# A change to a kernel

A Trainium2 kernel in raw Bass. Each change is traced through the code before it is run; then its result is given, and at the end why.

## The inputs

The reference program's inputs, by name, type and shape:

~~~text
L0_attn_encodings: float32 [1, 4096, 256]
L0_attn_attn_W: float32 [256, 768]
L0_attn_attn_b: float32 [768]
L0_attn_out_W: float32 [256, 256]
L0_attn_out_b: float32 [256]
L0_ffn_gate_w: float32 [256, 64]
L0_ffn_shared_gate_w: float32 [256, 1]
L0_ffn_shared_gate_up_w: float32 [256, 1024]
L0_ffn_shared_down_w: float32 [512, 256]
L0_ffn_expert_gate_up_w: float32 [64, 256, 256]
L0_ffn_expert_down_w: float32 [64, 128, 256]
L0_c: float32 [1, 256]
L0_wmod: float32 [256, 1536]
L1_attn_W_qkv: float32 [16, 256, 48]
L1_attn_W_out: float32 [16, 16, 256]
L1_ffn_gate_w: float32 [12, 256]
L1_ffn_expert_bias: float32 [12]
L1_ffn_w1: float32 [8, 512, 256]
L1_ffn_w2: float32 [8, 256, 512]
L1_c: float32 [1, 256]
L1_wmod: float32 [256, 1536]
~~~

## The kernel

This version passes the check below. Parts that the changes do not touch are left out, as marked.

~~~python
import concourse.bass as bass
import numpy as np
from concourse import mybir
from contextlib import ExitStack
F32 = mybir.dt.float32
BF16 = mybir.dt.bfloat16
I32 = mybir.dt.int32
U32 = mybir.dt.uint32
ALU = mybir.AluOpType
ACT = mybir.ActivationFunctionType
AX = mybir.AxisListType
P = 128
T = 4096
D = 256
KD = D // P
NT = T // P
CH = 512
NC = T // CH
TPC = CH // P
H = 16
HS = D // H
EPS = 1e-5
MASKED = -1e30
PARTS = 3
PAIRS = [(0, 0), (1, 0), (2, 0), (0, 1), (1, 1), (0, 2)]
SR = len(PAIRS) * HS
# ... lines 27 to 33 stand in the diff
IS = 512
ROW0 = D + E0
E1, EZ, F1 = 8, 4, 512
ET = E1 + EZ
class Env:
    pass
def new_sem(nc, e, name):
    e.sems.append(e.layer.enter_context(nc.semaphore(name)))
    return e.sems[-1]
def recycle_semaphores(nc, e):
    with nc.Block() as block:
        @block.sync
        def _(sp):
            for s in e.sems:
                sp.sem_clear(s)
    e.layer.close()
    e.sems = []
def settle(eng):
    eng.nop(nofuse=True)
def flat(ap):
    return ap.rearrange("p o d -> p (o d)")
def setup(nc, e, a):
    with ExitStack() as ctx:
        def sb(name, shape, dt=F32):
            return ctx.enter_context(nc.sbuf_tensor(name, shape, dt))
        def sem(name):
            return new_sem(nc, e, name)
# ... lines 61 to 68 left out
        rows = ctx.enter_context(nc.psum_tensor("rows", [P, 10, D], F32))
# ... lines 70 to 73 left out
        step = sem("setup_step")
        NS = 11
        with nc.Block() as block:
            @block.sync
            def _(sp):
# ... lines 79 to 91 left out
                for c in range(NC):
                    sp.dma_start(e.X[:, c * TPC:(c + 1) * TPC, :], xv[c]).then_inc(x_loaded, 16)
                sp.wait_ge(x_loaded, 16 * NC)
            @block.gpsimd
            def _(pool):
# ... lines 97 to 101 left out
                nc.gpsimd.memset(e.sum4[:, :], 0.0).then_inc(pool_step, 1)
# ... lines 103 to 109 left out
                for g in range(4):
                    pool.wait_ge(pool_step, 6 + g)
                    nc.gpsimd.affine_select(out=e.sum4[:, :], in_=e.sum4[:, :], compare_op=ALU.not_equal, fill=1.0,
                                            base=-VC * g, pattern=[[-1, VC]], channel_multiplier=1).then_inc(pool_step, 1)
                pool.wait_ge(const_made, 3)
                pool.wait_ge(pool_step, 10)
                nc.gpsimd.tensor_copy(e.ident_b[:, :], e.ident[:, :]).then_inc(const_made, 1)
# ... lines 117 to 121 left out
            def _(dve):
                n = [0]
                def link(ins):
                    n[0] += 1
                    ins.then_inc(step, 1)
                    dve.wait_ge(step, n[0])
                dve.wait_ge(silu_done, 1)
                dve.wait_ge(pool_step, 5)
                for l in range(2):
                    for k in range(KD):
                        nc.vector.tensor_scalar(c_rep[:, l, k, :], e.ones[:, :], c_silu[:, l, k:k + 1], None, ALU.mult).then_inc(rep_done, 1)
                dve.wait_ge(mod_done, 1)
                nc.vector.tensor_scalar(e.bias_qk[:, 0:KD], e.bias_qk[:, 0:KD], HS ** -0.5, None, ALU.mult)
# ... lines 135 to 139 left out
                nc.vector.tensor_copy(e.row_sb0[:, :], rows[:, 2, :])
                nc.vector.tensor_scalar(e.row_cb0[:, :], rows[:, 3, :], 1.0, None, ALU.add)
                nc.vector.tensor_copy(e.row_sb1[:, :], rows[:, 6, :])
                nc.vector.tensor_scalar(e.row_cb1[:, :], rows[:, 7, :], 1.0, None, ALU.add)
                for src, dst in ((0, e.row_ga0), (1, e.row_gb0), (4, e.row_ga1), (5, e.row_gb1)):
                    link(nc.vector.tensor_scalar(guard[:, 1, :], rows[:, src, :], 0.0, 2.0, ALU.is_ge, ALU.mult))
                    link(nc.vector.tensor_scalar(guard[:, 1, :], guard[:, 1, :], 1.0, None, ALU.subtract))
                    link(nc.vector.tensor_tensor(guard[:, 0, :], guard[:, 1, :], rows[:, src, :], ALU.mult))
                    link(nc.vector.tensor_scalar(guard[:, 0, :], guard[:, 0, :], 0.25, None, ALU.max))
                    link(nc.vector.tensor_tensor(dst[:, :], guard[:, 0, :], guard[:, 1, :], ALU.mult))
                link(nc.vector.tensor_tensor(e.row_ga1[:, :], e.row_ga1[:, :], rows[:, 8, :], ALU.mult))
                for k in range(KD):
                    nc.vector.tensor_tensor(e.w_out0[:, k, :], w_out0_raw[:, k, :], e.row_ga0[:, :], ALU.mult)
                link(nc.vector.tensor_tensor(e.b_out0[:, :], b_out0_raw[:, :], e.row_ga0[0:1, :], ALU.mult))
            @block.tensor
            def _(pe):
# ... lines 156 to 165 left out
                for j, (l, w) in enumerate(((0, 2), (0, 5), (0, 3), (0, 4), (1, 2), (1, 5), (1, 3), (1, 4))):
                    for k in range(KD):
                        nc.tensor.matmul(rows[:, j, :], c_rep[:, l, k, :], wmod[:, l, k, w * D:(w + 1) * D],
                                         start=(k == 0), stop=(k == KD - 1))
                for k in range(KD):
                    last = nc.tensor.matmul(rows[:, 8, :], e.ones[:, :], w_out1[:, k, :], start=(k == 0), stop=(k == KD - 1))
                last.then_inc(mod_done, 1)
def norm_stats(nc, e, dve, tag, step, stats_ready, root_done, src):
    n = 0
    for t in range(NT):
        nc.vector.bn_stats(e.bn6[:, t, :], src(t)).then_inc(step, 1)
    n += NT
    dve.wait_ge(step, n)
    for t in range(NT):
        nc.vector.bn_aggr(e.mv[:, t, :], e.bn6[:, t, :]).then_inc(step, 1)
    n += NT
    dve.wait_ge(step, n)
    nc.vector.tensor_scalar(e.var[:, :], e.mv[:, :, 1], EPS, None, ALU.add).then_inc(stats_ready, 1)
    dve.wait_ge(root_done, 1)
    nc.vector.reciprocal(e.rstd[:, :], e.root[:, :]).then_inc(step, 1)
    dve.wait_ge(step, n + 1)
    nc.vector.tensor_tensor(e.newt[:, :], e.rstd[:, :], e.rstd[:, :], ALU.mult).then_inc(step, 1)
    dve.wait_ge(step, n + 2)
    nc.vector.tensor_tensor(e.newt[:, :], e.newt[:, :], e.var[:, :], ALU.mult).then_inc(step, 1)
    dve.wait_ge(step, n + 3)
    nc.vector.tensor_scalar(e.newt[:, :], e.newt[:, :], -0.5, 1.5, ALU.mult, ALU.add).then_inc(step, 1)
    dve.wait_ge(step, n + 4)
    nc.vector.tensor_tensor(e.rstd[:, :], e.rstd[:, :], e.newt[:, :], ALU.mult).then_inc(step, 1)
    dve.wait_ge(step, n + 5)
    return n + 5
def project(nc, e, l, w_qkv, bias_v):
    with ExitStack() as ctx:
        def sb(name, shape, dt=F32):
            return ctx.enter_context(nc.sbuf_tensor(f"{name}{l}", shape, dt))
        def ps(name, shape):
            return ctx.enter_context(nc.psum_tensor(f"{name}{l}", shape, F32))
# ... lines 202 to 209 left out
        part = sb("part", [P, 2, PARTS, CH], BF16)
# ... lines 211 to 213 left out
        w_loaded, step, stats_ready, root_done = sem("w_loaded"), sem("step"), sem("stats"), sem("root")
# ... lines 215 to 221 left out
        with nc.Block() as block:
            @block.sync
            def _(sp):
                sp.dma_start(w[:, :, :, :], w_qkv.rearrange("(k p) s n -> p s k n", p=P)).then_inc(w_loaded, 16)
                if bias_v is not None:
                    sp.dma_start(bv[:, :], bias_v.to_broadcast([P, D])).then_inc(w_loaded, 16)
                def body(i):
                    for u in range(2):
                        for m in range(M):
# ... lines 231 to 235 left out
                            sp.dma_start(dst[:, g * P:(g + 1) * P, bass.ds(i * 2 * CH + u * CH, CH)].rearrange("s r t -> r s t"),
# ... lines 237 to 242 left out
            def _(dve):
                if bias_v is None:
                    nc.vector.memset(bv[:, :], 0.0).then_inc(step, 1)
                    dve.wait_ge(step, 1)
                norm_stats(nc, e, dve, l, sem("norm_step"), stats_ready, root_done, lambda t: e.X[:, t, :])
                if bias_v is not None:
                    dve.wait_ge(w_loaded, 32)
                def normalise(i, u):
                    for t in range(TPC):
                        tile = i * 2 * TPC + u * TPC + t
                        nc.vector.tensor_scalar(xn[:, u, t, :], flat(e.X[:, bass.ds(tile, 1), :]),
                                                e.mv[:, bass.ds(tile, 1), 0], e.rstd[:, bass.ds(tile, 1)],
                                                ALU.subtract, ALU.mult).then_inc(xn_ready, 1)
                def rests(i, u, m):
                    dve.wait_ge(first_ready, i * 2 * M + u * M + m + 1)
                    nc.vector.tensor_tensor(rest[:, m % 2, :], t32[:, m % 2, :], part[:, m % 2, 0, :], ALU.subtract).then_inc(rest_ready, 1)
                with dve.Fori(0, NC // 2, 1) as i:
                    for u in range(2):
                        normalise(i, u)
                        for m in range(M):
                            rests(i, u, m)
                        for q in range(TPC // 2):
                            dve.wait_ge(v_ready, i * 2 * 2 + u * 2 + q + 1)
                            for r in range(2):
                                tile = i * 2 * TPC + u * TPC + q * 2 + r
                                nc.vector.tensor_tensor(
                                    e.V[:, :, bass.ds(tile, 1), :].rearrange("p h o c -> p h (o c)"),
# ... lines 270 to 272 left out
            def _(act):
                act.wait_ge(stats_ready, 1)
                nc.scalar.activation(e.root[:, :], e.var[:, :], ACT.Sqrt).then_inc(root_done, 1)
                with act.Fori(0, NC // 2, 1) as i:
                    for u in range(2):
# ... lines 278 to 281 left out
                        for m in range(M):
                            n = i * 2 * M + u * M + m
                            act.wait_ge(qk_ready, n + 1)
                            scale = HS ** -0.5 if m < KD else 1.0
# ... lines 286 to 288 left out
                            else:
                                nc.scalar.activation(t32[:, m % 2, :], qk[:, m % 2, :], ACT.Copy, scale=scale).then_inc(t32_ready, 1)
                            act.wait_ge(t32_ready, n + 1)
                            act.wait_ge(stored[m % 2], (i * M + u * (M // 2) + m // 2) * 16)
                            nc.scalar.activation(part[:, m % 2, 0, :], t32[:, m % 2, :], ACT.Copy).then_inc(first_ready, 1)
                            act.wait_ge(rest_ready, n + 1)
                            nc.scalar.activation(part[:, m % 2, 1, :], rest[:, m % 2, :], ACT.Copy).then_inc(second_ready, 1)
            @block.gpsimd
            def _(pool):
                with pool.Fori(0, NC // 2, 1) as i:
                    for u in range(2):
                        for m in range(M):
                            pool.wait_ge(second_ready, i * 2 * M + u * M + m + 1)
                            nc.gpsimd.tensor_tensor(part[:, m % 2, 2, :], rest[:, m % 2, :], part[:, m % 2, 1, :],
                                                    ALU.subtract).then_inc(third_ready, 1)
            @block.tensor
            def _(pe):
                pe.wait_ge(w_loaded, 16 if bias_v is None else 32)
                with pe.Fori(0, NC // 2, 1) as i:
                    for u in range(2):
                        for k in range(KD):
                            pe.wait_ge(xn_ready, i * 2 * TPC + (u + 1) * TPC)
                            pe.wait_ge(hT_ready, i * 2 * KD + u * KD)
                            for t in range(TPC):
                                last = nc.tensor.transpose(tp[:, k, t * P:(t + 1) * P], xn[:, u, t, k * P:(k + 1) * P], e.ident[:, :])
                            last.then_inc(tp_ready, 1)
                        pe.wait_ge(hT_ready, i * 2 * KD + (u + 1) * KD)
                        for m in range(M):
# ... lines 317 to 320 left out
                            for k in range(KD):
                                last = nc.tensor.matmul(qk[:, m % 2, :], w[:, m // KD, k, (m % KD) * P:(m % KD + 1) * P],
                                                        hT[:, u, k, :], start=(k == 0), stop=(k == KD - 1))
                            last.then_inc(qk_ready, 1)
                        for q in range(TPC // 2):
                            pe.wait_ge(v_taken, i * 2 * TPC + u * TPC)
                            for r in range(2):
                                t = q * 2 + r
                                for k in range(KD):
                                    last = nc.tensor.matmul(vp[:, q, r, :], hT[:, u, k, t * P:(t + 1) * P], w[:, 2, k, :],
                                                            start=(k == 0), stop=(k == KD - 1))
                            last.then_inc(v_ready, 1)
def chunk_plan():
    plan = []
    for h in range(2):
        for j in reversed(range(NC)):
            for u in range(j + 1):
                plan.append((h, j, u, u == 0, u == j))
    return plan
def attention(nc, e, l):
    plan = chunk_plan()
    with ExitStack() as ctx:
        def sb(name, shape, dt=F32):
            return ctx.enter_context(nc.sbuf_tensor(f"{name}_a{l}", shape, dt))
        def ps(name, shape):
            return ctx.enter_context(nc.psum_tensor(f"{name}_a{l}", shape, F32))
        def sem(name):
            return new_sem(nc, e, f"at{l}_{name}")
        q_stack = [sb(f"q_stack{p}", [P, T], BF16) for p in range(2)]
        k_stack = [sb(f"k_stack{p}", [P, T], BF16) for p in range(2)]
# ... lines 351 to 365 stand in the diff
        top_ready, top_taken = sem("top_ready"), sem("top_taken")
        neg_ready, neg_rows_ready, neg_rows_set = sem("neg_ready"), sem("neg_rows_ready"), sem("neg_rows_set")
        out_ready, out_taken = sem("out_ready"), sem("out_taken")
        recip_done, step = sem("recip_done"), sem("step")
        LOADS = 2 * len(PAIRS) * 16
        ITERS = H // 2
        CHUNKS = 2 * NC
        def chunks_before(n):
            return (n // SLOTS) * CHUNKS + sum(1 for x in plan[:n % SLOTS] if x[4])
# ... lines 375 to 381 stand in the diff
                def load(p, head):
                    for n, (a, b) in enumerate(PAIRS):
                        sp.dma_start(q_stack[p][n * HS:(n + 1) * HS, :], e.q_heads[a, bass.ds(head, 1), :, :].rearrange("o r t -> (o r) t")
                                     ).then_inc(loaded[p], 16)
                        sp.dma_start(k_stack[p][n * HS:(n + 1) * HS, :], e.k_heads[b, bass.ds(head, 1), :, :].rearrange("o r t -> (o r) t")
                                     ).then_inc(loaded[p], 16)
                load(0, 0)
                load(1, 1)
                with sp.Fori(0, ITERS - 1, 1) as i:
                    for p in range(2):
                        sp.wait_ge(scores_ready, i * 2 * SLOTS + 2 * (HEAD2 * (p + 1)))
                        load(p, i * 2 + 2 + p)
                sp.wait_ge(scores_ready, (ITERS - 1) * 2 * SLOTS + 2 * HEAD2)
                load(0, 0)
                sp.wait_ge(loaded[0], LOADS * (ITERS + 1))
            @block.gpsimd
            def _(pool):
                for p in range(2):
                    nc.gpsimd.memset(k_stack[p][SR:P, :], 1.0).then_inc(ones_set, 1)
                pool.wait_ge(ones_set, 2)
                nc.gpsimd.memset(v_head[:, :, :, HS:VC], 0.0).then_inc(ones_set, 1)
                pool.wait_ge(ones_set, 3)
                nc.gpsimd.memset(v_head[:, :, :, HS:HS + 1], 1.0).then_inc(ones_set, 1)
                def stage(p, head):
                    nc.gpsimd.tensor_copy(v_head[:, p, :, 0:HS], e.V[:, bass.ds(head, 1), :, :].rearrange("p o t c -> p (o t) c")
                                          ).then_inc(v_staged, 1)
# ... lines 408 to 410 left out
                with pool.Fori(0, ITERS - 1, 1) as i:
                    for p in range(2):
                        pool.wait_ge(pv_done, i * SLOTS + HEAD2 * (p + 1))
                        stage(p, i * 2 + 2 + p)
            @block.tensor
            def _(pe):
                def main_scores(i, n, half):
                    h, j, u, first, last = plan[n % SLOTS]
                    if n > 0:
                        pe.wait_ge(exp_done, i * 2 * SLOTS + 2 * n + half - 1)
                    if half == 0 and first:
                        pe.wait_ge(neg_rows_set, i * CHUNKS + chunks_before(n) + 1)
                    for b in range(2):
                        kb = 2 * half + b
                        diag = u == j
                        c0 = P * kb if diag and j else 0
                        last_mm = nc.tensor.matmul(scores[:, half, b, c0:CH],
                                                   k_stack[h][0:MR, u * CH + kb * P:u * CH + (kb + 1) * P],
                                                   q_stack[h][0:MR, j * CH + c0:(j + 1) * CH], start=True, stop=not diag)
                        if diag:
                            m0 = P * kb if j else 0
                            last_mm = nc.tensor.matmul(scores[:, half, b, m0:P * (kb + 1)], e.ident_b[:, :],
                                                       e.mask_q[:, CH - (P * kb - m0):CH + P], start=False, stop=True)
                    last_mm.then_inc(scores_ready, 1)
                def top_scores(i, n, t):
                    h, j, u, first, last = plan[n % SLOTS]
                    m = 4 * n + t
                    if m >= 2:
                        pe.wait_ge(top_taken, i * TPC * SLOTS + m - 1)
                    if t == 0 and j == NC - 1 and first:
                        pe.wait_ge(loaded[h], i * LOADS + (n // SLOTS + 1) * LOADS)
                    diag = u == j
                    width = P * (t + 1) if diag else CH
                    last_mm = nc.tensor.matmul(tops[:, m % 2, 0:width], q_stack[h][0:SR, j * CH + t * P:j * CH + (t + 1) * P],
                                               k_stack[h][0:SR, u * CH:u * CH + width], start=True, stop=not diag)
# ... lines 446 to 469 stand in the diff
                    pe.wait_ge(exp_done, i * 2 * SLOTS + 2 * n + 2)
                    if first:
                        pe.wait_ge(acc_saved, i * CHUNKS + chunks_before(n))
                        if j == NC - 1:
                            pe.wait_ge(v_staged, i * 2 + h + 1)
                    for kb in range(TPC):
                        c0 = P * kb if u == j and j else 0
                        last_mm = nc.tensor.matmul(acc[VC * kb:VC * (kb + 1), c0:CH], v_head[:, h, u * TPC + kb, :],
                                                   prob[:, n % RING, kb, c0:CH], start=first, stop=last, skip_group_check=True)
                    last_mm.then_inc(pv_done, 1)
                pe.wait_ge(ones_set, 4)
                pe.wait_ge(loaded[1], LOADS)
# ... lines 482 to 489 stand in the diff
                    for n in range(SLOTS):
                        ahead = n + LOOK
                        main_scores(i, n + 1, 0)
                        top_scores(i, ahead, 0)
# ... lines 494 to 513 stand in the diff
                    c0 = 2 * P if u == j and j and half else 0
                    nc.scalar.activation(prob[:, n % RING, 2 * half:2 * half + 2, c0:CH], scores[:, half, :, c0:CH], ACT.Exp
                                         ).then_inc(exp_done, 1)
                def save(i, n):
                    act.wait_ge(pv_done, i * SLOTS + n + 1)
# ... lines 519 to 525 stand in the diff
                    for n in range(SLOTS):
                        if n >= RING:
# ... lines 528 to 583 stand in the diff
            return new_sem(nc, e, f"po_{name}")
        o_in = ctx.enter_context(nc.sbuf_tensor("o_in", [P, 2, TPC, D], F32))
        oT = ctx.enter_context(nc.sbuf_tensor("oT", [P, 2, KD, CH], F32))
        tp = ctx.enter_context(nc.psum_tensor("po_tp", [P, KD, CH], F32))
        y = ctx.enter_context(nc.psum_tensor("po_y", [P, 2, TPC, D], F32))
        staged, turned, oT_ready, y_ready, added = sem("staged"), sem("turned"), sem("oT"), sem("y"), sem("added")
        with nc.Block() as block:
            @block.gpsimd
            def _(pool):
                with pool.Fori(0, NC // 2, 1) as i:
                    for u in range(2):
                        pool.wait_ge(turned, i * 2)
                        nc.gpsimd.tensor_copy(o_in[:, u, :, :], e.O[:, bass.ds(i * 2 * TPC + u * TPC, TPC), :]).then_inc(staged, 1)
            @block.tensor
            def _(pe):
                with pe.Fori(0, NC // 2, 1) as i:
                    for u in range(2):
                        pe.wait_ge(staged, i * 2 + u + 1)
                        pe.wait_ge(oT_ready, (i * 2 + u) * KD)
                        for k in range(KD):
                            for t in range(TPC):
                                last = nc.tensor.transpose(tp[:, k, t * P:(t + 1) * P], o_in[:, u, t, k * P:(k + 1) * P], e.ident[:, :])
                        last.then_inc(turned, 1)
                        pe.wait_ge(oT_ready, (i * 2 + u + 1) * KD)
                        pe.wait_ge(added, i * 2)
                        for t in range(TPC):
                            for k in range(KD):
                                nc.tensor.matmul(y[:, u, t, :], oT[:, u, k, t * P:(t + 1) * P], e.w_out0[:, k, :], start=(k == 0), stop=False)
                            last = nc.tensor.matmul(y[:, u, t, :], e.ones[0:1, :], e.b_out0[:, :], start=False, stop=True)
                        last.then_inc(y_ready, 1)
            @block.scalar
            def _(act):
                with act.Fori(0, NC // 2, 1) as i:
                    for u in range(2):
                        act.wait_ge(turned, i * 2 + u + 1)
                        for k in range(KD):
                            nc.scalar.activation(oT[:, u, k, :], tp[:, k, :], ACT.Copy).then_inc(oT_ready, 1)
            @block.vector
            def _(dve):
                with dve.Fori(0, NC // 2, 1) as i:
                    for u in range(2):
                        dve.wait_ge(y_ready, i * 2 + u + 1)
                        x = e.X[:, bass.ds(i * 2 * TPC + u * TPC, TPC), :]
                        nc.vector.tensor_tensor(x, y[:, u, :, :], x, ALU.add).then_inc(added, 1)
def feed_norm(nc, e, l, gate_w, gate_bias, outs):
    with ExitStack() as ctx:
        def sb(name, shape, dt=F32):
            return ctx.enter_context(nc.sbuf_tensor(f"fn{l}_{name}", shape, dt))
        def ps(name, shape):
            return ctx.enter_context(nc.psum_tensor(f"fn{l}_{name}", shape, F32))
        def sem(name):
            return new_sem(nc, e, f"fn{l}_{name}")
        G = outs
# ... lines 637 to 650 left out
        ld, step, stats_ready, root_done = sem("ld"), sem("step"), sem("stats"), sem("root")
        xn_ready, turned, hT_ready, rows_ready, lg_ready, lg_taken = sem("xn"), sem("turned"), sem("hT"), sem("rows"), sem("lg"), sem("lg_taken")
# ... lines 653 to 656 left out
        NL = 1 if gate_bias is None else 2
        with nc.Block() as block:
            @block.sync
            def _(sp):
                sp.dma_start(gw[:, :, :], gate_w.rearrange("(k p) n -> p k n", p=P)).then_inc(ld, 16)
                if gate_bias is not None:
                    sp.dma_start(gb[:, :], gate_bias).then_inc(ld, 16)
                if l == 0:
                    table = e.table.rearrange("(c t p) w -> c p t w", t=TPC, p=P)
                    with sp.Fori(0, NC // 2, 1) as i:
                        for u in range(2):
                            sp.wait_ge(rows_ready, i * 2 + u + 1)
                            sp.dma_start(table[bass.ds(i * 2 + u, 1), :, :, 0:D].rearrange("o p t w -> (o p) t w"), row_h[:, u, :, :]).then_inc(stored, 16)
                    sp.wait_ge(stored, 16 * NC)
            @block.vector
            def _(dve):
                norm_stats(nc, e, dve, l, sem("norm_step"), stats_ready, root_done, lambda t: e.X[:, t, :])
                if l == 0:
                    dve.wait_ge(rank_ready, 1)
                    nc.vector.tensor_copy(rank[:, :], rank_i[:, :]).then_inc(step, 1)
                    dve.wait_ge(step, 1)
                STEPS = 2
                with dve.Fori(0, NC // 2, 1) as i:
                    for u in range(2):
                        dve.wait_ge(rows_ready, i * 2)
                        dve.wait_ge(turned, i * 2)
                        for t in range(TPC):
                            tile = i * 2 * TPC + u * TPC + t
                            nc.vector.tensor_scalar(xn[:, u, t, :], flat(e.X[:, bass.ds(tile, 1), :]), e.mv[:, bass.ds(tile, 1), 0],
                                                    e.rstd[:, bass.ds(tile, 1)], ALU.subtract, ALU.mult).then_inc(xn_ready, 1)
                        dve.wait_ge(lg_ready, i * 2 + u + 1)
                        logits = e.logits[:, bass.ds(i * 2 * TPC + u * TPC, TPC), :]
                        nc.vector.tensor_copy(logits, lg[:, :, 0:G]).then_inc(lg_taken, 1)
                        if l == 0:
# ... lines 691 to 698 left out
                            nc.vector.tensor_tensor(e.chosen[:, bass.ds(i * 2 * TPC + u * TPC, TPC), :], lg[:, :, 0:E0], left[:, :, :], ALU.not_equal).then_inc(scaled, 1)
                            dve.wait_ge(scaled, i * 2 + u + 1)
                            dve.wait_ge(sel_turned, i * 2)
                            nc.vector.tensor_tensor(sel[:, u, :, :], e.chosen[:, bass.ds(i * 2 * TPC + u * TPC, TPC), :],
                                                    rank[:, bass.ds(i * 2 * TPC + u * TPC, TPC)].rearrange("p (t o) -> p t o", o=1).to_broadcast([P, TPC, E0]),
                                                    ALU.mult).then_inc(sel_ready, 1)
            @block.gpsimd
            def _(pool):
                if l == 0:
                    nc.gpsimd.iota(rank_i[:, :], [[-P, NT]], base=T, channel_multiplier=-1).then_inc(rank_ready, 1)
                with pool.Fori(0, NC // 2, 1) as i:
                    for u in range(2):
# ... lines 711 to 714 left out
                        else:
                            dst = e.H[:, bass.ds(i * 2 * TPC + u * TPC, TPC), :]
                        wide = lambda row: row[:, :].rearrange("p (o d) -> p o d", o=1).to_broadcast([P, TPC, D])
                        nc.gpsimd.tensor_tensor(dst, xn[:, u, :, :], wide(row_c), ALU.mult).then_inc(copied, 1)
# ... lines 719 to 722 left out
            def _(act):
                act.wait_ge(stats_ready, 1)
                nc.scalar.activation(e.root[:, :], e.var[:, :], ACT.Sqrt).then_inc(root_done, 1)
                with act.Fori(0, NC // 2, 1) as i:
                    for u in range(2):
                        act.wait_ge(turned, i * 2 + u + 1)
                        act.wait_ge(lg_ready, i * 2)
                        for k in range(KD):
                            nc.scalar.activation(hTc[:, u, k, :], tp[:, k, :], ACT.Identity,
                                                 bias=e.col[:, sb_ + k:sb_ + k + 1], scale=e.col[:, cb + k:cb + k + 1]).then_inc(hT_ready, 1)
                            nc.scalar.activation(e.hT[:, k, bass.ds(i * 2 * CH + u * CH, CH)], tp[:, k, :], ACT.Identity,
                                                 bias=e.col[:, sb_ + k:sb_ + k + 1], scale=e.col[:, cb + k:cb + k + 1]).then_inc(hT_ready, 1)
                        if l == 0:
                            act.wait_ge(sel_turned, i * 2 + u + 1)
                            nc.scalar.activation(e.order[E0 * u:E0 * (u + 1), bass.ds(i * CH, CH)], turned_sel[E0 * u:E0 * (u + 1), :], ACT.Copy).then_inc(order_ready, 1)
            @block.tensor
            def _(pe):
                pe.wait_ge(ld, 16 * NL)
                with pe.Fori(0, NC // 2, 1) as i:
                    for u in range(2):
                        pe.wait_ge(xn_ready, i * 2 * TPC + (u + 1) * TPC)
                        pe.wait_ge(hT_ready, (i * 2 + u) * 2 * KD)
                        for k in range(KD):
                            for t in range(TPC):
                                last = nc.tensor.transpose(tp[:, k, t * P:(t + 1) * P], xn[:, u, t, k * P:(k + 1) * P], e.ident[:, :])
                        last.then_inc(turned, 1)
# ... lines 749 to 752 left out
                        for t in range(TPC):
                            for k in range(KD):
                                last = nc.tensor.matmul(lg[:, t, 0:G], hTc[:, u, k, t * P:(t + 1) * P], gw[:, k, :],
                                                        start=(k == 0), stop=(k == KD - 1 and gate_bias is None))
                            if gate_bias is not None:
                                last = nc.tensor.matmul(lg[:, t, 0:G], e.ones[0:1, :], gb[:, :], start=False, stop=True)
                        last.then_inc(lg_ready, 1)
                        if l == 0:
                            pe.wait_ge(sel_ready, i * 2 + u + 1)
                            pe.wait_ge(order_ready, i * 2 + u)
                            for t in range(TPC):
                                last = nc.tensor.matmul(turned_sel[E0 * u:E0 * (u + 1), t * P:(t + 1) * P], sel[:, u, t, :], e.ident[:, :],
                                                        start=True, stop=True)
                            last.then_inc(sel_turned, 1)
def shared_expert(nc, e, a):
    with ExitStack() as ctx:
        def sb(name, shape, dt=F32):
            return ctx.enter_context(nc.sbuf_tensor(f"se_{name}", shape, dt))
        def ps(name, shape):
            return ctx.enter_context(nc.psum_tensor(f"se_{name}", shape, F32))
        def sem(name):
            return new_sem(nc, e, f"se_{name}")
        FT = IS // P
# ... lines 776 to 784 left out
        both = sb("both", [E0, 2, CAP])
# ... lines 786 to 795 left out
        with nc.Block() as block:
            @block.sync
            def _(sp):
# ... lines 799 to 803 left out
                with sp.Fori(0, NC, 1) as i:
                    sp.wait_ge(x_ready, i + 1)
                    sp.dma_start(xs[bass.ds(i, 1)].rearrange("o p t d -> (o p) t d"), e.X[:, bass.ds(i * TPC, TPC), :]).then_inc(stored, 16)
# ... lines 807 to 812 left out
            def _(dve):
# ... lines 814 to 821 left out
                nc.vector.tensor_tensor(weight[:, :, :], experts, wide(0), ALU.subtract).then_inc(softmax_in, 1)
# ... lines 823 to 826 left out
                nc.vector.tensor_tensor(weight[:, :, :], weight[:, :, :], wide(2), ALU.mult).then_inc(weight_ready, 1)
                dve.wait_ge(tanh_done, 1)
                nc.vector.tensor_scalar(sig[:, :], sig[:, :], 0.5, 0.5, ALU.mult, ALU.add).then_inc(sig_ready, 1)
                dve.wait_ge(sig_ready, 1)
                with dve.Fori(0, NC // 2, 1) as i:
                    for u in range(2):
                        for f in range(FT):
                            m = u * FT + f
                            dve.wait_ge(silu_ready, i * 2 * FT + m + 1)
                            nc.vector.tensor_tensor(aT[:, u, f, :], silu[:, m % 2, :], up[:, m % 2, 1, :], ALU.mult).then_inc(a_ready, 1)
                            if f % 2 == 0:
# ... lines 838 to 845 left out
                                nc.vector.tensor_copy(cand[:, bass.ds(i * 2 * rounds * 8 + r * 8, 8)], eight[:, r, :]).then_inc(found, 1)
                        dve.wait_ge(y_ready, i * 2 + u + 1)
                        for t in range(TPC):
                            tile = i * 2 * TPC + u * TPC + t
                            nc.vector.scalar_tensor_tensor(shared_y[:, u, t, :], y[:, t, :], sig[:, bass.ds(tile, 1)], e.row_gb0[:, :],
                                                           ALU.mult, ALU.mult).then_inc(y_taken, 1)
# ... lines 852 to 876 left out
            def _(pe):
                pe.wait_ge(ld, 32)
                with pe.Fori(0, NC // 2, 1) as i:
                    for u in range(2):
                        for f in range(FT):
                            m = u * FT + f
                            pe.wait_ge(a_ready, i * 2 * FT + max(m - 1, 0))
                            for s in range(2):
                                for k in range(KD):
                                    last = nc.tensor.matmul(up[:, m % 2, s, :], wu[:, k, s * IS + f * P:s * IS + (f + 1) * P],
                                                            e.hT[:, k, bass.ds(i * 2 * CH + u * CH, CH)], start=(k == 0), stop=(k == KD - 1))
                            last.then_inc(up_ready, 1)
                        pe.wait_ge(a_ready, i * 2 * FT + (u + 1) * FT)
                        pe.wait_ge(y_taken, i * 2 * TPC + u * TPC)
                        for t in range(TPC):
                            for f in range(FT):
                                last = nc.tensor.matmul(y[:, t, :], aT[:, u, f, t * P:(t + 1) * P], wd[:, f, :], start=(f == 0), stop=(f == FT - 1))
                        last.then_inc(y_ready, 1)
                pe.wait_ge(chain, 4 + 2 * (CAP // 8))
                nc.tensor.transpose(tk[:, :], first[:, :], e.ident[0:E0, 0:E0]).then_inc(tk_ready, 1)
def routed_experts(nc, e, a):
    R = 4
    with ExitStack() as ctx:
        def sb(name, shape, dt=F32):
            return ctx.enter_context(nc.sbuf_tensor(f"re_{name}", shape, dt))
        def ps(name, shape):
            return ctx.enter_context(nc.psum_tensor(f"re_{name}", shape, F32))
# ... lines 904 to 907 left out
        rows = sb("rows", [P, R, ROW0])
# ... lines 909 to 924 left out
        with nc.Block() as block:
            @block.sync
            def _(sp):
                with sp.Fori(0, E0 // R, 1) as i:
                    for r in range(R):
                        sp.wait_ge(y_ready, i * R)
                        sp.dma_start(wu[:, r, :, :], a.L0_up[bass.ds(i * R + r, 1)].rearrange("o (k p) n -> p (o k) n", p=P)).then_inc(w_loaded[r], 16)
                        sp.dma_start(wd[:, r, :], a.L0_down[bass.ds(i * R + r, 1)].rearrange("o p n -> (o p) n")).then_inc(w_loaded[r], 16)
            @block.gpsimd
            def _(pool):
                with pool.Fori(0, E0 // R, 1) as i:
                    for r in range(R):
                        nc.gpsimd.tensor_copy(at[:, r, 0:1], e.from_token[:, bass.ds(i * R + r, 1)]).then_inc(at_ready, 1)
# ... lines 938 to 952 left out
            def _(pe):
                def turn(i, r):
                    pe.wait_ge(gathered[r], i * 16 + 16)
                    pe.wait_ge(rT_ready, i * R + max(r - 1, 0))
                    for k in range(KD):
                        last = nc.tensor.transpose(tp[:, r % 2, k, :], rows[:, r, k * P:(k + 1) * P], e.ident[:, :])
                    last.then_inc(tp_ready, 1)
                with pe.Fori(0, E0 // R, 1) as i:
                    for r in range(R):
# ... lines 962 to 965 left out
                        for k in range(KD):
                            last = nc.tensor.matmul(up[:, r % 2, :], rT[:, r % 2, k, :], wu[:, r, k, :], start=(k == 0), stop=(k == KD - 1))
# ... lines 968 to 1030 left out
def feed_experts(nc, e, a):
    with ExitStack() as ctx:
        def sb(name, shape, dt=F32):
            return ctx.enter_context(nc.sbuf_tensor(f"fe_{name}", shape, dt))
        def ps(name, shape):
            return ctx.enter_context(nc.psum_tensor(f"fe_{name}", shape, F32))
        def sem(name):
            return new_sem(nc, e, f"fe_{name}")
        FT = F1 // P
# ... lines 1040 to 1058 left out
        with nc.Block() as block:
# ... lines 1060 to 1142 left out
            def _(pe):
                def hidden(i, p, c):
                    m = p * NC + c
                    for f in range(FT):
                        pe.wait_ge(a_ready, (i * 2 * NC + m - 1) * FT + f + 1 if m else i * 2 * NC * FT)
                        for k in range(KD):
                            last = nc.tensor.matmul(hid[:, f, :], w1[:, p, k, f * P:(f + 1) * P], e.hT[:, k, c * CH:(c + 1) * CH],
                                                    start=(k == 0), stop=(k == KD - 1))
                        last.then_inc(hid_ready, 1)
                def down(i, p, c):
# ... lines 1153 to 1155 left out
                    for t in range(TPC):
                        for f in range(FT):
                            last = nc.tensor.matmul(y[:, c % 2, t, :], aT[:, c % 2, f, t * P:(t + 1) * P], w2[:, p, f, :],
# ... lines 1159 to 1168 left out
def program(nc, a, stop=99):
    e = Env()
    with ExitStack() as ctx:
# ... lines 1172 to 1174 left out
        def sb(name, shape, dt=F32):
            return ctx.enter_context(nc.sbuf_tensor(name, shape, dt))
        def dram(name, shape, dt=F32):
            return nc.dram_tensor(name, shape, dt, kind="Internal").ap()
        e.X = sb("X", [P, NT, D])
        e.ident, e.ident_b = sb("ident", [P, P]), sb("ident_b", [P, P], BF16)
        e.ones, e.sum4 = sb("ones", [P, P]), sb("sum4", [P, VC])
# ... lines 1182 to 1193 left out
        with ExitStack() as att:
            e.V = att.enter_context(nc.sbuf_tensor("V", [P, H, NT, HS], F32))
            e.O = att.enter_context(nc.sbuf_tensor("O", [P, NT, D], F32))
# ... lines 1197 to 1205 left out
        with ExitStack() as ffn:
            e.hT = ffn.enter_context(nc.sbuf_tensor("hT_0", [P, KD, T], F32))
# ... lines 1208 to 1221 left out
        with ExitStack() as att:
            e.V = att.enter_context(nc.sbuf_tensor("V1", [P, H, NT, HS], F32))
            e.O = att.enter_context(nc.sbuf_tensor("O1", [P, NT, D], F32))
# ... lines 1225 to 1230 left out
        with ExitStack() as ffn:
            e.hT = ffn.enter_context(nc.sbuf_tensor("hT_1", [P, KD, T], F32))
            e.H = ffn.enter_context(nc.sbuf_tensor("H_1", [P, NT, D], F32))
# ... lines 1234 to 1284 left out
~~~

## The check

Each version is built for the chip and then run in the instruction-level simulator with its race detector on. The run must end, and the outputs must be finite and agree with the reference within bounds. A version can fail by a data race, a semaphore race, a deadlock, NaN or inf, wrong values, a read of memory that it has not written, or a refusal by the build. The simulator fills memory that was never written with NaN and refuses most reads of bytes that still belong to an earlier tile. The race detector takes semaphore waits and drains, with what follows from them, as order. Queue order serves between TensorE's matmuls and transposes, except in the row-tile case below; on another engine it does not order a compute instruction's write after an earlier compute instruction's read, whatever the distance. It also counts as data races, when nothing orders them, two engines on one PSUM bank and 32-partition quadrant, reads included; two matmuls from different row tiles of one tiling mode into one bank and quadrant; and two Pool instructions in which different Q7 cores both read or both write the same 16 partitions, the cores being counted from each operand's start partition. A wait on an engine's compute instruction covers its earlier compute instructions. Most reads of SBUF or PSUM bytes last written under another tensor's name are refused, padding included.

## Change 1, to the kernel above

~~~diff
--- before.py
+++ after.py
@@ -27,7 +27,7 @@
 MR = SR + PARTS
 VC = 32
 QUADS = NC * (NC + 1) // 2
-LOOK = 11
+LOOK = 12
 SLOTS = 2 * QUADS
 RING = 3
 E0, I0, CAP, TOPK = 64, 128, 128, 8
@@ -351,15 +351,17 @@
         v_head = sb("v_head", [P, 2, NT, VC])
         prob = sb("prob", [P, RING, TPC, CH])
         acc_sb = sb("acc_sb", [P, CH])
-        block_max = sb("block_max", [P, TPC, NC])
+        block_max = sb("block_max", [P, 2, TPC, NC])
         neg_max = sb("neg_max", [P, TPC])
-        neg_rest = sb("neg_rest", [P, 2, TPC])
+        neg_rest = sb("neg_rest", [P, TPC])
         neg_part = sb("neg_part", [P, TPC, PARTS], BF16)
         recip = sb("recip", [P, TPC])
         scores = ps("scores", [P, 2, 2, CH])
         tops = ps("tops", [P, 2, CH])
         acc = ps("acc", [P, CH])
         aux = ps("aux", [P, CH])
+        neg_ps = aux[:, 0:CH // 2].bitcast(BF16)
+        out_ps = aux[:, CH // 2:CH // 2 + TPC * VC].rearrange("p (t c) -> p t c", t=TPC)
         loaded = [sem("loaded0"), sem("loaded1")]
         ones_set, v_staged = sem("ones_set"), sem("v_staged")
         scores_ready, exp_done, pv_done, acc_saved = sem("scores_ready"), sem("exp_done"), sem("pv_done"), sem("acc_saved")
@@ -375,7 +377,7 @@
         def chunk_of(c):
             return (c // NC) % 2, NC - 1 - c % NC
         HEAD2 = QUADS
-        assert not plan[LOOK - 1][4] and not plan[LOOK - 2][4] and SLOTS % RING == 0
+        assert SLOTS % RING == 0 and not any(plan[LOOK - d][4] for d in (1, 2, 3))
         with nc.Block() as block:
             @block.sync
             def _(sp):
@@ -446,24 +448,18 @@
                     if diag:
                         last_mm = nc.tensor.matmul(tops[:, m % 2, t * P:width], e.ident_b[:, :], e.mask_k[:, :], start=False, stop=True)
                     last_mm.then_inc(top_ready, 1)
-                def aux_free(i, rows, outs):
-                    if rows:
-                        pe.wait_ge(neg_rows_set, i * CHUNKS + rows)
-                    if outs is not None:
-                        pe.wait_ge(out_taken, i * CHUNKS + outs)
-                def neg_rows(i, c, outs):
+                def neg_rows(i, c):
                     pe.wait_ge(neg_ready, i * CHUNKS + c + 1)
-                    aux_free(i, c, outs)
+                    if c:
+                        pe.wait_ge(neg_rows_set, i * CHUNKS + c)
                     for t in range(TPC):
-                        last_mm = nc.tensor.matmul(aux[SR:SR + PARTS, t * P:(t + 1) * P], neg_part[:, t, :], e.ident_b[:, :],
-                                                   start=True, stop=True)
+                        last_mm = nc.tensor.transpose(neg_ps[SR:SR + PARTS, t * P:(t + 1) * P], neg_part[:, t, :], e.ident_b[:, :])
                     last_mm.then_inc(neg_rows_ready, 1)
-                def outputs(i, c, rows):
+                def outputs(i, c):
                     pe.wait_ge(acc_saved, i * CHUNKS + c + 1)
-                    aux_free(i, rows, c)
+                    pe.wait_ge(out_taken, i * CHUNKS + c)
                     for t in range(TPC):
-                        last_mm = nc.tensor.matmul(aux[:, t * VC:(t + 1) * VC], acc_sb[:, t * P:(t + 1) * P], e.sum4[:, :],
-                                                   start=True, stop=True)
+                        last_mm = nc.tensor.matmul(out_ps[:, t, :], acc_sb[:, t * P:(t + 1) * P], e.sum4[:, :], start=True, stop=True)
                     last_mm.then_inc(out_ready, 1)
                 def weigh(i, n):
                     h, j, u, first, last = plan[n]
@@ -482,8 +478,8 @@
                 for n in range(LOOK):
                     for t in range(TPC):
                         top_scores(0, n, t)
-                    if plan[n][4]:
-                        neg_rows(0, chunks_before(n), None)
+                    if n >= 2 and plan[n - 2][4]:
+                        neg_rows(0, chunks_before(n - 2))
                 main_scores(0, 0, 0)
                 main_scores(0, 0, 1)
                 with pe.Fori(0, ITERS, 1) as i:
@@ -494,20 +490,19 @@
                         main_scores(i, n + 1, 1)
                         top_scores(i, ahead, 1)
                         top_scores(i, ahead, 2)
-                        if plan[(ahead - 1) % SLOTS][4]:
-                            neg_rows(i, chunks_before(ahead - 1), chunks_before(max(n - 1, 0)))
+                        if plan[(ahead - 2) % SLOTS][4]:
+                            neg_rows(i, chunks_before(ahead - 2))
                         weigh(i, n)
                         top_scores(i, ahead, 3)
                         if n > 0 and plan[n - 1][4]:
-                            outputs(i, chunks_before(n - 1), chunks_before(ahead))
-                        if n == SLOTS - 1:
-                            outputs(i, CHUNKS - 1, chunks_before(ahead))
+                            outputs(i, chunks_before(n - 1))
+                    outputs(i, CHUNKS - 1)
             @block.scalar
             def _(act):
                 def neg_rows_out(i, c):
                     act.wait_ge(neg_rows_ready, i * CHUNKS + c + 1)
                     h, j = chunk_of(c)
-                    nc.scalar.activation(q_stack[h][SR:SR + PARTS, j * CH:(j + 1) * CH], aux[SR:SR + PARTS, :], ACT.Copy).then_inc(neg_rows_set, 1)
+                    nc.scalar.activation(q_stack[h][SR:SR + PARTS, j * CH:(j + 1) * CH], neg_ps[SR:SR + PARTS, :], ACT.Copy).then_inc(neg_rows_set, 1)
                 def exps(i, n, half):
                     h, j, u, first, last = plan[n % SLOTS]
                     act.wait_ge(scores_ready, i * 2 * SLOTS + 2 * n + half + 1)
@@ -519,7 +514,7 @@
                     if chunks_before(n):
                         act.wait_ge(out_ready, i * CHUNKS + chunks_before(n))
                     nc.scalar.activation(acc_sb[:, :], acc[:, :], ACT.Copy).then_inc(acc_saved, 1)
-                for n in range(LOOK):
+                for n in range(LOOK - 2):
                     if plan[n][4]:
                         neg_rows_out(0, chunks_before(n))
                 with act.Fori(0, ITERS, 1) as i:
@@ -528,56 +523,63 @@
                             act.wait_ge(pv_done, i * SLOTS + n - RING + 1)
                         exps(i, n, 0)
                         exps(i, n, 1)
-                        if n and plan[(n + LOOK - 2) % SLOTS][4]:
-                            neg_rows_out(i, chunks_before(n + LOOK - 2))
+                        if n and plan[(n + LOOK - 3) % SLOTS][4]:
+                            neg_rows_out(i, chunks_before(n + LOOK - 3))
                         if n and plan[n - 1][4]:
                             save(i, n - 1)
-                    if plan[(SLOTS + LOOK - 2) % SLOTS][4]:
-                        neg_rows_out(i, chunks_before(SLOTS + LOOK - 2))
                     save(i, SLOTS - 1)
             @block.vector
             def _(dve):
-                CHAIN = 4
-                def tops_down(i, n):
+                CHAIN = 3
+                def top(i, n, t):
                     h, j, u, first, last = plan[n % SLOTS]
+                    m = 4 * n + t
+                    dve.wait_ge(top_ready, i * TPC * SLOTS + m + 1)
+                    width = P * (t + 1) if u == j else CH
+                    nc.vector.tensor_reduce(block_max[:, j % 2, t, u:u + 1], tops[:, m % 2, 0:width], AX.X, ALU.max).then_inc(top_taken, 1)
+                def negate(i, n, s):
+                    j, c = plan[n % SLOTS][1], chunks_before(n)
+                    seen = i * CHUNKS * CHAIN + CHAIN * c
+                    if s == 0:
+                        dve.wait_ge(top_taken, i * TPC * SLOTS + TPC * (n + 1))
+                        if c:
+                            dve.wait_ge(neg_rows_ready, i * CHUNKS + c)
+                        nc.vector.tensor_reduce(neg_part[:, :, 0], block_max[:, j % 2, :, 0:j + 1], AX.X, ALU.max, negate=True)
+                        nc.vector.tensor_reduce(neg_max[:, :], block_max[:, j % 2, :, 0:j + 1], AX.X, ALU.max, negate=True).then_inc(step, 1)
+                    elif s == 1:
+                        dve.wait_ge(step, seen + 1)
+                        nc.vector.tensor_tensor(neg_rest[:, :], neg_max[:, :], neg_part[:, :, 0], ALU.subtract).then_inc(step, 1)
+                    elif s == 2:
+                        dve.wait_ge(step, seen + 2)
+                        nc.vector.tensor_copy(neg_part[:, :, 1], neg_rest[:, :]).then_inc(step, 1)
+                    else:
+                        dve.wait_ge(step, seen + 3)
+                        nc.vector.tensor_tensor(neg_part[:, :, 2], neg_rest[:, :], neg_part[:, :, 1], ALU.subtract).then_inc(neg_ready, 1)
+                def normalise(i, c, s):
+                    h, j = chunk_of(c)
+                    if s == 0:
+                        dve.wait_ge(out_ready, i * CHUNKS + c + 1)
+                        nc.vector.reciprocal(recip[:, :], out_ps[:, :, HS]).then_inc(recip_done, 1)
+                    else:
+                        dve.wait_ge(recip_done, i * CHUNKS + c + 1)
+                        nc.vector.tensor_tensor(e.O[:, j * TPC:(j + 1) * TPC, bass.ds((i * 2 + h) * HS, HS)],
+                                                out_ps[:, :, 0:HS], recip[:, :].rearrange("p (t o) -> p t o", o=1).to_broadcast([P, TPC, HS]),
+                                                ALU.mult).then_inc(out_taken, 1)
+                def tops_down(i, n, out_chunk):
                     for t in range(TPC):
-                        m = 4 * n + t
-                        dve.wait_ge(top_ready, i * TPC * SLOTS + m + 1)
-                        width = P * (t + 1) if u == j else CH
-                        nc.vector.tensor_reduce(block_max[:, t, u:u + 1], tops[:, m % 2, 0:width], AX.X, ALU.max).then_inc(top_taken, 1)
-                    if last:
-                        c = chunks_before(n)
-                        links = i * CHUNKS * CHAIN + CHAIN * c
-                        dve.wait_ge(top_taken, i * TPC * SLOTS + TPC * (n + 1))
-                        nc.vector.tensor_reduce(neg_max[:, :], block_max[:, :, 0:j + 1], AX.X, ALU.max, negate=True).then_inc(step, 1)
-                        dve.wait_ge(step, links + 1)
-                        if c > 0:
-                            dve.wait_ge(neg_rows_ready, i * CHUNKS + c)
-                        nc.vector.tensor_copy(neg_part[:, :, 0], neg_max[:, :]).then_inc(step, 1)
-                        dve.wait_ge(step, links + 2)
-                        nc.vector.tensor_tensor(neg_rest[:, 0, :], neg_max[:, :], neg_part[:, :, 0], ALU.subtract).then_inc(step, 1)
-                        dve.wait_ge(step, links + 3)
-                        nc.vector.tensor_copy(neg_part[:, :, 1], neg_rest[:, 0, :]).then_inc(step, 1)
-                        dve.wait_ge(step, links + 4)
-                        nc.vector.tensor_tensor(neg_part[:, :, 2], neg_rest[:, 0, :], neg_part[:, :, 1], ALU.subtract).then_inc(neg_ready, 1)
-                def normalise(i, c):
-                    h, j = chunk_of(c)
-                    dve.wait_ge(out_ready, i * CHUNKS + c + 1)
-                    sums = aux[:, 0:TPC * VC].rearrange("p (t c) -> p t c", t=TPC)
-                    nc.vector.reciprocal(recip[:, :], sums[:, :, HS]).then_inc(recip_done, 1)
-                    dve.wait_ge(recip_done, i * CHUNKS + c + 1)
-                    nc.vector.tensor_tensor(e.O[:, j * TPC:(j + 1) * TPC, bass.ds((i * 2 + h) * HS, HS)],
-                                            sums[:, :, 0:HS], recip[:, :].rearrange("p (t o) -> p t o", o=1).to_broadcast([P, TPC, HS]),
-                                            ALU.mult).then_inc(out_taken, 1)
+                        top(i, n, t)
+                        if n and plan[(n - 1) % SLOTS][4]:
+                            negate(i, n - 1, t)
+                        if out_chunk is not None and t in (1, 3):
+                            normalise(i, out_chunk, t // 2)
                 for n in range(LOOK):
-                    tops_down(0, n)
+                    tops_down(0, n, None)
                 with dve.Fori(0, ITERS, 1) as i:
                     for n in range(SLOTS):
-                        tops_down(i, n + LOOK)
-                        if n > 0 and plan[n - 1][4]:
-                            normalise(i, chunks_before(n - 1))
-                        if n == SLOTS - 1:
-                            normalise(i, CHUNKS - 1)
+                        tops_down(i, n + LOOK, chunks_before(n - 2) if n > 1 and plan[n - 2][4] else None)
+                    for c in (CHUNKS - 2, CHUNKS - 1):
+                        normalise(i, c, 0)
+                        normalise(i, c, 1)
 def project_out(nc, e):
     with ExitStack() as ctx:
         def sem(name):
~~~

### Trace

1. The hunks in order.
- `LOOK` goes from 11 to 12.
- `block_max` gains a parity axis and `neg_rest` loses one. `neg_ps` and `out_ps` become two views of the PSUM tensor `aux`.
- The assert now tests `plan[11]`, `plan[10]` and `plan[9]`.
- `aux_free` is removed. `neg_rows` becomes a transpose that waits on `neg_ready` and `neg_rows_set`; `outputs` waits on `acc_saved` and `out_taken`.
- The TensorE prologue and loop issue `neg_rows` two slots behind `top_scores`; the last `outputs` leaves the slot loop.
- ScalarE reads `neg_ps`; its prologue runs to `LOOK - 2`, its loop index is `n + LOOK - 3`, and its tail `neg_rows_out` goes.
- VectorE is split into `top`, `negate` and `normalise` stages, `CHAIN = 3`, with `normalise` two slots behind.

2. The plan. `QUADS = 36`, `SLOTS = 72`, `CHUNKS = 16`. The last slots L of the chunks are 7, 14, 20, 25, 29, 32, 34, 35, then 43, 50, 56, 61, 65, 68, 70, 71. None of 9, 10, 11 is a last slot and 72 % 3 = 0, so the assert holds. In loop slots, for a chunk ending at L: `negate` runs in `tops_down(L + 1)`, `neg_rows` at TensorE slot L - 10, `neg_rows_out` at ScalarE slot L - 9, `outputs` at the end of TensorE slot L + 1, `normalise` at VectorE slot L + 2.

3. Operands. `aux` is 512 fp32 per partition, 2 KiB, one bank. `neg_ps` is bytes 0 to 1023 as 512 bf16, used on partitions `SR = 96` to 98, quadrant 3. `out_ps` is fp32 columns 256 to 383 on all 128 partitions. The Trainium skill, "PSUM — Partial Sum Buffer", states that transposes write the input dtype uncast and land correctly with aligned even runs; each run here is 128 bf16 from byte 256·t. The four transposes write all 512 columns that ScalarE reads. `outputs` uses `start=True`, so cleared written-bits do no harm. SBUF grows by about 112 bytes per partition. On a max reduction into bf16 `neg_part`, the Trainium skill does not say whether the builder objects.

4. Coverage and counts. TensorE's prologue handles `plan[0..9]` and slot 0 handles `plan[10]`; ScalarE's prologue handles 0 to 9 and its slot 1 handles 10. Slot 79 (chunk 16) is negated in `tops_down(80)`, transposed at slot 69 and copied at slot 70. The removed tail tested `plan[9]` under the old `LOOK`, which is not a last slot, so no increment goes with it. `step` rises at s = 0, 1, 2, three per chunk, matching `CHAIN`. The loop normalises chunks 0 to 13 (L = 68 at slot 70) and the tail does 14 and 15: sixteen `out_taken` per trip.

5. Can the waits form a cycle? The tight places are adjacent last slots. `negate(35, 0)` waits `neg_rows_ready` 7, from `neg_rows(6)` at TensorE slot 24. That follows `top_scores(36, 2)`, whose wait `top_taken >= m - 1 = 145` is met by `top(36, 0)`, issued before the `negate`. `outputs(7)` at slot 36 waits `out_taken` 7, from `normalise(6, 1)` at VectorE slot 36, which needs `top_scores(48, 3)`, issued just before `outputs`. `main_scores(36, 0)` at slot 35 needs chunk 8, copied at ScalarE slot 34 after `exps(34)`, whose scores came at slot 33. The final `outputs(15)` waits on the tail's `normalise(14, 1)`, which needs only `outputs(14)`. No cycle shows in these places.

6. VectorE's SBUF hazards. `top(L + 1, t)` now writes `block_max` around the reductions of chunk L. Is the slot the same? `j % 2` alternates, including j = 0 to j = 7. A parity is rewritten two chunks later, after `dve.wait_ge(step, seen + 1)` has covered both reductions. That wait also covers the `neg_part[:, :, 0]` write, which carries no increment, being the earlier instruction. The rewrite of `neg_part` and `neg_rest` follows `neg_rows_ready >= c`, which follows `neg_ready` of the previous chunk. `recip` is rewritten after `out_ready`, behind `out_taken`. All of these close.

7. The waits lost with `aux_free`: `neg_rows` no longer waits on `out_taken`, and `outputs` no longer waits on `neg_rows_set`. The two views have disjoint columns but share the bank and quadrant 3. The same PSUM page states that two engines on one bank and quadrant collide at disjoint columns too, reads included, and the check counts this as a race. Do other waits keep the users apart? For i = 0:
- `neg_rows` slots: 4, 10, 15, 19, 22, 24, 25. ScalarE reads: 5, 11, 16, 20, 23, 25, 26.
- `outputs` slots: 8, 15, 21, 26. `normalise` slots: 9, 16, 22, 27.

8. First meetings. ScalarE's read at slot 5 precedes `outputs(0)` at slot 8, which waits `acc_saved` 1 from `save(7)`, a later ScalarE instruction. `normalise(0, 1)` at VectorE slot 9 is issued after `negate(20, 3)`, so `neg_ready` does not cover it for `neg_rows(2)` at slot 10. However, `top_scores(22, 2)` first waits for `top(22, 0)`, a later VectorE instruction, and that covers it. ScalarE's read at slot 11 follows through `neg_rows_ready` 3. Slots 4 to 11 are ordered.

9. Slots 15 and 16. TensorE slot 15 issues `main_scores(16, 0)`, `main_scores(16, 1)`, `neg_rows(3)`, `weigh(15)`, `top_scores(27, 3)` and then `outputs(1)`, which writes `out_ps[:, t, :]` on all quadrants. ScalarE slot 16 reads `neg_ps[SR:SR + PARTS, :]` in `neg_rows_out(3)`.
- Is the read after the write? ScalarE's slot 16 waits are `pv_done >= 14`, `scores_ready >= 33` and 34, and `neg_rows_ready >= 4`. All come from TensorE instructions issued before `outputs(1)`. `save(14)` at slot 15 waits `pv_done >= 15` and `out_ready >= 1`.
- Is the write after the read? TensorE has waited `exp_done >= 32` (`exps(15, 1)`), `neg_rows_set >= 3`, `acc_saved >= 2` (`save(14)`, slot 15) and `out_taken >= 1`. The `top_taken` waits lead through VectorE, which waits on no ScalarE semaphore. Nothing reaches ScalarE slot 16.

The old call waited `neg_rows_set` for `chunks_before(ahead)`; that line is gone. The TensorE write and the ScalarE read of the `aux` bank, quadrant 3, are unordered.

10. A second pair in slot 16. `nc.vector.reciprocal(recip[:, :], out_ps[:, :, HS])` follows `top(28, 1)`, behind `main_scores(17, 1)` and its wait `exp_done >= 34`, which is `exps(16, 1)`. `neg_rows_out(3)` comes after that instruction on ScalarE, so the wait does not cover it, and ScalarE waits on nothing from this `normalise`. Two readers share the quadrant without order.

11. Weighing. Counts, coverage and SBUF hazards close, and no printed line forces a build refusal, though the bf16 reduction and the transpose to partition 96 leave a small doubt. The missing order in step 9 follows from the semaphore waits alone, so it holds on every schedule, in the first trip of the first `attention` call. The run is expected to stop on a PSUM bank conflict on `aux` between `outputs(1)` and `neg_rows_out(3)`, with the pair in step 10 close behind.

Verdict before the run: it fails with a data race (chance of passing: 4 in 100).

### Result

The version failed with a data race.

~~~text
PsumBankConflict: PSUM bank conflict (core 0): Activation READ(aux_a0) and the earlier PE WRITE(aux_a0) both use PSUM bank 7, partitions 96-127, and nothing orders them: the earlier instruction is PE instruction #550 and engine Activation is only synchronized with PE instructions through #541.
Prior Instruction I-1813 :  PE Matmult out=[dt.float32@aux_a0_set+352:[[512, 128], [1, 32]]] in=[dt.float32@sum4_set:[[32, 128], [1, 32]], dt.float32@acc_sb_a0_set+384:[[512, 128], [1, 128]]] start_tensor_calc=True stop_tensor_calc=True tile_size=(128, 128) tile_position=(0, 0)  update:S[at0_out_ready]++1
Current Instruction I-4101 : ACT Activation wait:S[at0_neg_rows_ready]>=R[Activation_tmp_4098] out=[dt.bfloat16@q_stack0_a0_set+395264:[[4096, 3], [1, 512]]] in=[dt.bfloat16@aux_a0_set+98304:[[1024, 3], [1, 512]], 0, 1, 0] func=ActivationFunctionType.Copy  update:S[at0_neg_rows_set]++1
~~~

## Trying a fix

Step 9 found it. `aux_a0_set+352` with `acc_sb` +384 is `outputs(1)`, t = 3, PE #550; Activation, synchronized through #541, reads for chunk 3, since `q_stack0` +395264 is row 96, j = 4. Both handovers, including step 10's, need their waits back.

~~~diff
--- before.py
+++ after.py
@@ -449,6 +449,8 @@
                         last_mm = nc.tensor.matmul(tops[:, m % 2, t * P:width], e.ident_b[:, :], e.mask_k[:, :], start=False, stop=True)
                     last_mm.then_inc(top_ready, 1)
-                def neg_rows(i, c):
+                def neg_rows(i, c, outs=None):
                     pe.wait_ge(neg_ready, i * CHUNKS + c + 1)
+                    if outs is not None:
+                        pe.wait_ge(out_taken, i * CHUNKS + outs)
                     if c:
                         pe.wait_ge(neg_rows_set, i * CHUNKS + c)
@@ -456,6 +458,7 @@
                         last_mm = nc.tensor.transpose(neg_ps[SR:SR + PARTS, t * P:(t + 1) * P], neg_part[:, t, :], e.ident_b[:, :])
                     last_mm.then_inc(neg_rows_ready, 1)
-                def outputs(i, c):
+                def outputs(i, c, rows):
                     pe.wait_ge(acc_saved, i * CHUNKS + c + 1)
+                    pe.wait_ge(neg_rows_set, i * CHUNKS + rows)
                     pe.wait_ge(out_taken, i * CHUNKS + c)
                     for t in range(TPC):
@@ -492,10 +495,10 @@
                         top_scores(i, ahead, 2)
                         if plan[(ahead - 2) % SLOTS][4]:
-                            neg_rows(i, chunks_before(ahead - 2))
+                            neg_rows(i, chunks_before(ahead - 2), chunks_before(max(n - 1, 0)))
                         weigh(i, n)
                         top_scores(i, ahead, 3)
                         if n > 0 and plan[n - 1][4]:
-                            outputs(i, chunks_before(n - 1))
-                    outputs(i, CHUNKS - 1)
+                            outputs(i, chunks_before(n - 1), chunks_before(ahead - 1))
+                    outputs(i, CHUNKS - 1, chunks_before(SLOTS + LOOK - 2))
             @block.scalar
             def _(act):
@@ -571,6 +574,6 @@
                         if n and plan[(n - 1) % SLOTS][4]:
                             negate(i, n - 1, t)
-                        if out_chunk is not None and t in (1, 3):
-                            normalise(i, out_chunk, t // 2)
+                        if out_chunk is not None and t in (1, 2):
+                            normalise(i, out_chunk, t - 1)
                 for n in range(LOOK):
                     tops_down(0, n, None)
~~~

Each `outputs` now follows every issued copy, and each looped `neg_rows` every issued `normalise`, so all three engines take turns on the bank. The new risk is deadlock: at slots 22 and 58 `neg_rows` needs the `normalise` of the same slot, whose second stage would await `top_scores(ahead, 3)`; moved to t = 2, it does not. Slot 15 needs four copies, slot 69 seventeen, both reachable. A hidden value or SBUF fault remains possible. Chance of passing: 87 in 100.

The patched version passed the check.

The run confirms that the restored waits and the moved `normalise` stage end normally with right values; the patched version was not run on a chip. It cures the fault by real order, giving up the overlap of the two uses of `aux` and the two-step spacing of the `normalise` stages. The deadlock at slots 22 and 58 follows from the printed waits; no run tested the restored waits without the moved stage.

## Why change 1 failed

Disjoint columns do not separate two engines in PSUM. The check and the Trainium skill, "PSUM — Partial Sum Buffer", both go by bank and 32-partition quadrant. In the passing kernel `aux_free` kept the users in turn: `neg_rows_set` held `outputs` behind ScalarE's reads, and `out_taken` held `neg_rows` behind VectorE's. On a chip an overlap would raise `PSUM_COLLISION` and can give ScalarE wrong data (not run).

The trace in hindsight. The forecast before the first run was right, and step 9 decided it. The run settles step 11's doubts: it reached the conflict, so the build had accepted the bf16 reduction and the transpose to partition 96. Step 10's second pair was not reported by itself; in the patched version `out_ready` follows `neg_rows_set`, so `normalise` comes after that read. Step 8 stops at slot 11 and so does not meet a third pair: at slot 22 `neg_rows(5)` writes after only `top(34, 0)` is known done, while `normalise(2, 0)` comes later on VectorE, behind `top(34, 1)`, which waits only for TensorE work issued before `neg_rows(5)`. The restored `out_taken` wait orders it.

To carry over. When two uses of one PSUM tensor are moved to disjoint columns and their mutual waits are dropped, check whether they still share a bank and 32-partition quadrant. If they do, list each engine's slot of access and find a semaphore order for every pair on different engines. Before restoring a wait, check that what it waits for does not need work issued after it.
